# A change to a kernel

A Trainium2 kernel in Tile. Each change is traced through the code before it is run; then its result is given, and at the end why.

## The inputs

The reference program's inputs, by name, type and shape:

~~~text
L0_attn_hidden_states: float32 [4, 256, 512]
L0_attn_Wq: float32 [512, 512]
L0_attn_Wk: float32 [128, 512]
L0_attn_Wv: float32 [128, 512]
L0_attn_Wo: float32 [512, 512]
L0_ffn_w_gate: float32 [8, 170, 64]
L0_ffn_w_up: float32 [8, 170, 64]
L0_ffn_w_down: float32 [8, 64, 170]
L1_attn_Wq: float32 [512, 512]
L1_attn_Wk: float32 [512, 512]
L1_attn_Wv: float32 [512, 512]
L1_attn_Wo: float32 [512, 512]
L1_ffn_qweight: int32 [64, 512]
L1_ffn_qzeros: int32 [4, 64]
L1_ffn_scales: float16 [4, 512]
L1_ffn_g_idx: int32 [512]
L1_ffn_bias: float16 [512]
L2_attn_Wq: float32 [512, 512]
L2_attn_Wk: float32 [512, 128]
L2_attn_Wv: float32 [512, 128]
L2_attn_Wo: float32 [512, 512]
L2_ffn_w1: float32 [1792, 512]
L2_ffn_w1_scale: float32 [14, 4]
L2_ffn_w3: float32 [1792, 512]
L2_ffn_w3_scale: float32 [14, 4]
L2_ffn_w2: float32 [512, 1792]
L2_ffn_w2_scale: float32 [4, 14]
L3_attn_Wq: float32 [512, 512]
L3_attn_Wk: float32 [512, 128]
L3_attn_Wv: float32 [512, 128]
L3_attn_Wo: float32 [512, 512]
L3_ffn_U1: float32 [512, 128]
L3_ffn_V1: float32 [128, 2752]
L3_ffn_U2: float32 [1376, 128]
L3_ffn_V2: float32 [128, 512]
L3_ffn_b1: float32 [2752]
L3_ffn_b2: float32 [512]
~~~

## The kernel

This version passes the check below. Parts that the changes do not touch are left out, as marked.

~~~python
import math
from contextlib import ExitStack
import numpy as np
import concourse.bass as bass
import concourse.tile as tile
from concourse import mybir
from concourse.masks import make_identity
F32 = mybir.dt.float32
F32R = mybir.dt.float32r
BF16 = mybir.dt.bfloat16
F16 = mybir.dt.float16
I32 = mybir.dt.int32
# ... lines 13 to 17 left out
P = 128
D = 512
NB = 4
S = 256
NH = 32
# ... lines 23 to 26 left out
KROWS = 105
# ... lines 28 to 84 left out
def prep(inp):
    f = {k: np.asarray(v) for k, v in inp.items()}
    wall, where = [], {}
    def add(name, arr):
        where[name] = (sum(a.shape[0] for a in wall), arr.shape[0])
        wall.append(np.ascontiguousarray(arr, dtype=arr.dtype))
# ... lines 91 to 129 left out
    wd = f["L0_ffn_w_down"]
# ... lines 131 to 133 left out
        for i, d0, n in segs:
# ... lines 135 to 165 left out
    sd = np.zeros((P, 11, 8), np.float32)
    for t, segs in enumerate(L0_TILES):
        row = 0
        for i, d0, n in segs:
# ... lines 170 to 172 left out
    rowc = np.zeros((9, 2, S), np.float32)
    for j, cut in enumerate(CUTS):
        rowc[j, 0] = (np.arange(S) < cut)
        rowc[j, 1] = np.where(np.arange(S) >= cut, -BIG, 0.0)
    rowc[6:, 1] = 1.0
    a["rowc"] = np.concatenate([np.zeros((96, 512), np.float32), rowc.reshape(9, 512)])
    m32 = np.where(np.arange(32)[None, :] > np.arange(32)[:, None], -BIG, 0.0).astype(np.float32)
    a["m32"] = np.ascontiguousarray(np.tile(m32, (1, 4)))
    a["shq"] = ((np.arange(P) % 8) * 4).astype(np.int32).reshape(P, 1)
    a["shz"] = np.tile((np.arange(8) * 4).astype(np.int32), (4, 64))
    a["gid"] = np.arange(4, dtype=np.float32).reshape(4, 1)
# ... lines 184 to 186 left out
    return a, where
class Builder:
    def __init__(self, ctx, tc, A, where, out, nlayers=4):
        self.tc, self.nc, self.A, self.where, self.out = tc, tc.nc, A, where, out
        self.ctx = ctx
# ... lines 192 to 198 stand in the diff
        self.ps = pool("ps", space=PSUM)
        self.dr = pool("dr", space=DRAM)
    def uid(self, s):
        self.n += 1
        return f"{s}_{self.n}"
    def t(self, tag, shape, dtype, bufs):
        return self.sb.tile(shape, dtype, tag=tag, name=self.uid(tag), bufs=bufs)
    def p(self, tag, bufs, shape=(P, 512), dtype=F32):
# ... lines 207 to 285 stand in the diff
        nc.gpsimd.tensor_tensor(dst[:, 1, :], src, dst[:, 0, :], ALU.subtract)
    def wtile(self):
        return self.t("w", [P, 2, 512], F32R, self.NW)
    def piece(self, name, j, scale=None):
# ... lines 290 to 296 stand in the diff
                st.rearrange("p (a b) -> p a b", a=4),
                st.rearrange("p (a b) -> p a b", a=4),
                scale.unsqueeze(2).broadcast_to([P, 4, 128]),
                ALU.mult,
            )
        w = self.wtile()
        self.split(w, st)
        return w
    def mac(self, out, lw, rw, first, last):
# ... lines 306 to 311 left out
        for n, (i, j) in enumerate(combos):
            nc.tensor.matmul(out, lw[i], rw[j], start=first and n == 0, stop=last and n == len(combos) - 1)
    def norm(self, b, xs):
        nc = self.nc
        mv = self.t("mv", [P, 2, 2], F32, 2)
        for i in range(2):
            st6 = self.t("st6", [P, 6], F32, 2)
            nc.vector.bn_stats(st6, xs[i])
            nc.vector.bn_aggr(mv[:, i, :], st6)
        v = self.t("nv", [P, 2], F32, 2)
        y = self.t("ny", [P, 2], F32, 2)
        z = self.t("nz", [P, 2], F32, 2)
        nc.vector.tensor_scalar(v, mv[:, :, 1], EPS, None, ALU.add)
        yi = y.bitcast(I32)
        nc.vector.tensor_scalar(yi, v.bitcast(I32), 1, None, ALU.logical_shift_right)
        nc.vector.tensor_scalar(yi, yi, -1.0, float(0x5F3759DF), ALU.mult, ALU.add)
        for _ in range(3):
            nc.vector.tensor_tensor(z, y, y, ALU.mult)
            nc.vector.scalar_tensor_tensor(z, z, -0.5, v, ALU.mult, ALU.mult)
            nc.vector.scalar_tensor_tensor(y, z, 1.5, y, ALU.add, ALU.mult)
        xT = self.xT[b // 2]
        for i in range(2):
            xn = self.fwork()
            nc.vector.tensor_scalar(xn, xs[i], mv[:, i, 0:1], y[:, i : i + 1], ALU.subtract, ALU.mult)
            pt = self.mm()
            for kt in range(4):
                nc.tensor.transpose(pt[:, kt * P : (kt + 1) * P], xn[:, kt * P : (kt + 1) * P], self.ident)
            sl = slice((b % 2) * S + i * P, (b % 2) * S + (i + 1) * P)
            pt3 = pt.rearrange("p (k t) -> p k t", k=4)
            nc.scalar.copy(xT[:, 0, :, sl], pt3)
            nc.vector.tensor_tensor(xT[:, 1, :, sl], pt3, xT[:, 0, :, sl], ALU.subtract)
    def xt(self, pair, kt, sl=slice(0, 512)):
        return (self.xT[pair][:, 0, kt, sl], self.xT[pair][:, 1, kt, sl])
    @staticmethod
    def wk(w, kt):
# ... lines 347 to 360 stand in the diff
            t23 = t2.rearrange("p (b s) -> p b s", b=2)
            nc.vector.tensor_tensor(q3, ps3, cos[:, None, :].broadcast_to([P, 2, S]), ALU.mult)
            nc.vector.tensor_tensor(t23[0:64], ps3[64:128], sin[64:128, None, :].broadcast_to([64, 2, S]), ALU.mult)
            nc.vector.tensor_tensor(t23[64:128], ps3[0:64], sin[0:64, None, :].broadcast_to([64, 2, S]), ALU.mult)
            nc.vector.tensor_tensor(q, q, t2, ALU.add)
        nc.scalar.copy(pr[:, 0, :], q)
        nc.gpsimd.tensor_tensor(q, q, pr[:, 0, :], ALU.subtract)
        nc.vector.tensor_copy(pr[:, 1, :], q)
        nc.vector.tensor_tensor(pr[:, 2, :], q, pr[:, 1, :], ALU.subtract)
        for b in range(2):
            nc.sync.dma_start(dst[b], pr[:, :, b * S : (b + 1) * S])
    def project(self, layer, pair, W):
        nc = self.nc
        nk = 4 if layer == 1 else 1
        qd = self.dr.tile([3, P, 2, 4, S], BF16, tag="qd", name=self.uid("qd"), bufs=2)
        kd = self.dr.tile([2, nk, 3, P, S], BF16, tag=f"kd{nk}", name=self.uid("kd"), bufs=2)
        for kind, n in (("k", nk), ("q", 4)):
            for r in range(n):
                ps = self.mm()
                for kt in range(4):
                    self.mac(ps, self.wk(W[kind][r], kt), self.xt(pair, kt), kt == 0, kt == 3)
                if kind == "q":
                    dst = [qd[:, :, b, r, :].rearrange("c p s -> p c s") for b in range(2)]
                else:
                    dst = [kd[b, r].rearrange("c p s -> p c s") for b in range(2)]
                self.parts(layer, ps, dst)
        if layer != 1:
            ps = self.mm()
            for kt in range(4):
                self.mac(ps, self.wk(W["v"][0], kt), self.xt(pair, kt), kt == 0, kt == 3)
            vt = self.fwork()
            nc.scalar.copy(vt, ps)
            for b in (2 * pair, 2 * pair + 1):
# ... lines 394 to 400 stand in the diff
            if layer != 1:
                nc.tensor.transpose(pv[:, 0:P], vt[:, bb * S + kt * P : bb * S + (kt + 1) * P], self.ident)
                pv5 = pv[:, 0:P].rearrange("p (h c d) -> p h c d", h=2, d=16)
                for h in range(2):
                    nc.scalar.copy(V[0][:, kt, h, :, 16 * h : 16 * h + 16], pv5[:, h])
            else:
                tok = slice(bb * S + kt * P, bb * S + (kt + 1) * P)
                for k4 in range(4):
                    w = W["v"][k4]
                    self.mac(pv, self.xt(b // 2, k4, tok), (w[:, 0, :], w[:, 1, :]), k4 == 0, k4 == 3)
                pv5 = pv.rearrange("p (t h c d) -> p t h c d", t=4, h=2, d=16)
                for t in range(4):
                    for h in range(2):
                        nc.scalar.copy(V[t][:, kt, h, :, 16 * h : 16 * h + 16], pv5[:, t, h])
    class Unit:
        pass
    def unit_load(self, layer, b, rh, qd, kd):
        nc = self.nc
        u = self.Unit()
# ... lines 420 to 428 stand in the diff
                        u.K[r][p0 : p0 + 16 * n].rearrange("p g s -> p (g s)"),
                        src[None].broadcast_to([n, 16, 8 * S]),
                    )
        for p0, n in ((0, 3), (48, 2), (80, 1)):
            nc.sync.dma_start(
                u.Q[p0 : p0 + 16 * n],
                qd[0:n, :, bb, 2 * rh : 2 * rh + 2].rearrange("c (d g) r s -> (c d) g r s", g=8),
            )
        return u
    def unit_max(self, u):
        nc = self.nc
        Q, K, causal = u.Q, u.K, u.causal
        m = self.t("m", [P, 2, 16], F32, 2)
        kr0 = KROWS - 3
        for qt in range(2):
            nkey = P if (causal and qt == 0) else S
            nh = 512 // nkey
            for h0 in range(0, 16, nh):
                ps = self.sc()
                for j in range(nh):
                    g, r = divmod(h0 + j, 2)
# ... lines 450 to 456 stand in the diff
                    )
                ps3 = ps.rearrange("p (h k) -> p h k", k=nkey)
                if causal:
                    for i in range(4):
                        k0 = nkey - P + i * 32
# ... lines 462 to 470 left out
                nc.vector.tensor_reduce(m[:, qt, h0 : h0 + nh], ps3, AX.X, ALU.max, negate=True)
                yield
# ... lines 473 to 479 left out
        for qt in range(2):
# ... lines 481 to 484 left out
    def unit_values(self, u):
        nc = self.nc
        Q, K, V, causal = u.Q, u.K, u.V, u.causal
# ... lines 488 to 504 left out
        for half in range(2):
# ... lines 506 to 538 left out
            else:
                for tt in range(2):
                    pts = []
                    for c in range(4):
                        g = half * 4 + c
                        ps = self.sc()
                        for kt in range(2):
                            nc.tensor.matmul(
                                ps[:, kt * S : (kt + 1) * S],
                                K[tt][0:KROWS, g, kt * P : (kt + 1) * P],
                                Q[0:KROWS, g, tt, :],
# ... lines 550 to 553 left out
                        yield
                    for kt in range(2):
                        for c in range(4):
                            avmm(
                                c,
                                av[half][:, tt * S : (tt + 1) * S],
                                V[2 * u.rh + tt][:, kt, half, c, :],
                                pts[c][:, kt * S : (kt + 1) * S],
                                kt == 0,
                                kt == 1,
                            )
        num = self.work()
        nc.scalar.copy(num, av[0])
        rc = self.t("rc", [P, 16, 2], F32, 2)
        for half in range(2):
            sums = self.work()
            nc.vector.transpose(sums, av[half])
            d4 = sums.rearrange("p (b h s) -> p b h s", b=16, h=2)
            nc.vector.reciprocal(rc[:, :, half : half + 1], d4[:, :, 1 - half, 0:1])
        nc.vector.copy_predicated(num, self.hmask.broadcast_to([P, 512]), av[1])
        rx = self.work()
        nc.vector.tensor_copy(
            rx.rearrange("p (b h s) -> p b h s", b=16, h=2), rc.unsqueeze(3).broadcast_to([P, 16, 2, 16])
        )
        rt = self.work()
        nc.vector.transpose(rt, rx)
        nc.vector.tensor_tensor(num, num, rt, ALU.mult)
# ... lines 581 to 619 stand in the diff
            w = W["o"][r]
            self.mac(ps, (lhs(r, 0), lhs(r, 1)), (w[:, 0, :], w[:, 1, :]), r == 0, r == 3)
        s_out(qt, ps)
    def gated(self, pg, pu, tscale, bg=None, bu=None):
        nc = self.nc
        th = self.fwork()
        h = self.fwork()
        if bg is None:
            nc.scalar.activation(th, pg, AF.Tanh, scale=tscale)
            nc.vector.scalar_tensor_tensor(h, th, 1.0, pg, ALU.add, ALU.mult)
            nc.vector.tensor_tensor(h, h, pu, ALU.mult)
        else:
            nc.scalar.activation(th, pg, AF.Tanh, scale=tscale, bias=bg[1])
            z = self.fwork()
            nc.scalar.activation(z, pg, AF.Identity, bias=bg[0])
            nc.vector.scalar_tensor_tensor(h, th, 1.0, z, ALU.add, ALU.mult)
            nc.vector.scalar_tensor_tensor(h, pu, bu, h, ALU.add, ALU.mult)
        hs = self.t("hs", [P, 2, 512], F32R, self.NH)
        self.split(hs, h)
        return hs
    def silu_inplace(self, i):
        nc = self.nc
# ... lines 642 to 648 stand in the diff
            for tt in range(4):
                i = pair * 4 + tt
                ps = self.mm()
                n = len(wd)
                for j in range(n):
                    h = hs[pair][j]
                    sl = slice(tt * P, (tt + 1) * P)
                    self.mac(ps, (h[:, 0, sl], h[:, 1, sl]), wd[j], j == 0, j == n - 1)
                if chunk_first:
                    nc.scalar.activation(self.f[i], ps, AF.Copy if isinstance(cf, float) else AF.Identity, scale=cf)
                else:
# ... lines 660 to 665 stand in the diff
        for i in range(q):
            b = a + (n - a) // (q - i)
            out.append(range(a, b))
            a = b
        return out
    def ffn0(self):
        nc, A = self.nc, self.A
        ones = self.c.tile([P, P], F32, tag="ones", name="ones")
        nc.vector.memset(ones, 1.0)
        base = {}
        thr = self.c.tile([P, 3, 3], F32, tag="thr", name="thr")
        acc = self.t("acc3", [P, 6], F32, 1)
        nc.vector.memset(acc, 0.0)
        raw = {}
        for n, name in enumerate(("wg0", "wu0", "wd0s")):
# ... lines 681 to 687 stand in the diff
                )
                halves.append(r)
            pt = self.mm()
            nc.vector.tensor_tensor(acc[:, 2 * n : 2 * n + 1], acc[:, 2 * n : 2 * n + 1], acc[:, 2 * n + 1 : 2 * n + 2], ALU.add)
            nc.tensor.matmul(pt[:, 0:1], ones, acc[:, 2 * n : 2 * n + 1], start=True, stop=True)
            nc.vector.tensor_scalar(thr[:, n, 0:1], pt[:, 0:1], 1.0 / 87040.0, None, ALU.mult)
# ... lines 694 to 706 stand in the diff
        chunks = self.chunks(11, self.CH)
        for ci, ch in enumerate(chunks):
            wd, hs = [], [[], []]
            for t in ch:
                w = self.wtile()
                for n in range(2):
                    wv = w[:, n, :].rearrange("p (k m) -> p k m", k=4)
                    row = 0
                    for k, d0, cnt in L0_TILES[t]:
                        for kt in range(4):
# ... lines 717 to 729 stand in the diff
                    st3, st3, self.sgn[:, 32 + t * 8 : 40 + t * 8].unsqueeze(2).broadcast_to([P, 8, 64]), ALU.mult
                )
                a = self.fwork()
                nc.vector.tensor_scalar(a, st, thr[:, 2, 2:3], None, ALU.is_lt)
                if len(wd) % 2 == 0:
                    wd2 = self.wtile()
                d = wd2[:, len(wd) % 2, :]
                nc.vector.scalar_tensor_tensor(d, st, thr[:, 2, 1:2], a, ALU.is_gt, ALU.subtract)
                wd.append((d[:nrow],))
                for pair in range(2):
                    pg, pu = self.mm(), self.mm()
                    for kt in range(4):
                        self.mac(pg[:nrow], (w[:, 0, kt * P : kt * P + nrow],), self.xt(pair, kt), kt == 0, kt == 3)
                    for kt in range(4):
                        self.mac(pu[:nrow], (w[:, 1, kt * P : kt * P + nrow],), self.xt(pair, kt), kt == 0, kt == 3)
                    th = self.fwork()
                    h = self.fwork()
                    nc.scalar.activation(th[:nrow], pg[:nrow], AF.Tanh, scale=thr[:nrow, 0, 1:2])
                    nc.vector.scalar_tensor_tensor(h[:nrow], th[:nrow], 1.0, pg[:nrow], ALU.add, ALU.mult)
                    nc.vector.tensor_tensor(h[:nrow], h[:nrow], pu[:nrow], ALU.mult)
# ... lines 750 to 761 stand in the diff
        zii = zi.bitcast(I32)[:4]
        nc.vector.tensor_tensor(
            zii.rearrange("p (a b) -> p a b", b=8),
            qz.unsqueeze(2).broadcast_to([4, 64, 8]),
            shzi[:4].rearrange("p (a b) -> p a b", b=8),
# ... lines 767 to 773 stand in the diff
        nc.vector.tensor_copy(zs[:, 1, :], s16)
        gi = self.fwork().bitcast(I32)[:4]
        nc.sync.dma_start(gi, A["gi"].broadcast_to([4, 512]))
        gf = self.fwork()[:4]
        gn = self.fwork()[:4]
        nc.vector.tensor_copy(gf, gi)
        nc.vector.tensor_scalar(gn, gf, 0.0, 4.0, ALU.is_lt, ALU.mult)
        nc.vector.tensor_tensor(gf, gf, gn, ALU.add)
# ... lines 782 to 799 stand in the diff
            )
            nc.vector.tensor_tensor(qii, qii, shq.broadcast_to([P, 512]), ALU.logical_shift_right)
            nc.vector.tensor_scalar(qii, qii, 15, None, ALU.bitwise_and)
            pz, psc = self.mm(), self.mm()
            nc.tensor.matmul(pz, oh[:, kt * P : (kt + 1) * P], zs[:, 0, :], start=True, stop=True)
            nc.tensor.matmul(psc, oh[:, kt * P : (kt + 1) * P], zs[:, 1, :], start=True, stop=True)
            qf = self.fwork()
            nc.vector.tensor_copy(qf, qii)
            nc.vector.tensor_tensor(qf, qf, pz, ALU.subtract)
            w16 = self.fwork().bitcast(F16)[:, :512]
            nc.vector.tensor_tensor(w16, qf, psc, ALU.mult)
            if kt % 2 == 0:
                w2 = self.wtile()
            w = w2[:, kt % 2, :]
            nc.vector.tensor_copy(w, w16)
            ws.append(w)
        for i in range(8):
# ... lines 817 to 825 stand in the diff
        nc.sync.dma_start(
            sc.rearrange("p a b c -> p (a b c)"),
            A["s2"].rearrange("a b c -> (a b c)")[None, :].broadcast_to([P, 168]),
        )
        chunks = self.chunks(14, self.CH)
        for ci, ch in enumerate(chunks):
            hs, wd = [[], []], []
            for ft in ch:
                w1 = self.piece("w13", 2 * ft, sc[:, 0, ft, :])
                w3 = self.piece("w13", 2 * ft + 1, sc[:, 1, ft, :])
                for pair in range(2):
                    pg, pu = self.mm(), self.mm()
                    for kt in range(4):
                        self.mac(pg, self.wk(w1, kt), self.xt(pair, kt), kt == 0, kt == 3)
# ... lines 840 to 864 stand in the diff
        ztt = self.wtile().bitcast(F32)
        zt = [ztt[:, i, :] for i in range(2)]
        chunks = self.chunks(11, self.CH)
        chunks = [range(0, 2), range(2, 4), range(4, 6), range(6, 8), range(8, 10), range(10, 11)]
        for ci, ch in enumerate(chunks):
            hs = [[], []]
            for ft in ch:
                if ft % 2 == 0:
                    v1 = self.piece("fv1", ft // 2)
                o = (ft % 2) * 2
                for pair in range(2):
                    pg, pu = self.mm(), self.mm()
                    self.mac(pg, self.wk(v1, o), pr[pair], True, True)
                    self.mac(pu, self.wk(v1, o + 1), pr[pair], True, True)
# ... lines 879 to 884 stand in the diff
                ps = self.mm()
                for j, ft in enumerate(ch):
                    h = hs[pair][j]
                    self.mac(ps, self.wk(u2, ft % 4), (h[:, 0, :], h[:, 1, :]), j == 0, j == len(ch) - 1)
                if ci == 0:
                    nc.scalar.copy(zt[pair], ps)
                else:
                    nc.vector.tensor_tensor(zt[pair], ps, zt[pair], ALU.add)
        v2 = self.piece("fv2", 0)
        for pair in range(2):
            z = self.t("at", [P, 2, 512], F32R, 2)
            self.split(z, zt[pair])
            for tt in range(4):
                i = pair * 4 + tt
# ... lines 899 to 959 stand in the diff
    arrays, where = prep(inputs)
    nc = _bacc.Bacc("TRN2", target_bir_lowering=False, num_devices=1)
    A, feed = {}, {}
    for k, v in arrays.items():
        v = np.ascontiguousarray(v)
        feed[f"in_{k}_dram"] = v
        A[k] = nc.dram_tensor(f"in_{k}_dram", v.shape, mybir.dt.from_np(v.dtype), kind="ExternalInput").ap()
    out = nc.dram_tensor("out_0_dram", (1024, 512), F32, kind="ExternalOutput").ap()
    with tile.TileContext(nc) as tc, ExitStack() as ctx:
        Builder(ctx, tc, A, where, out).run()
    r = _run(nc, [feed], core_ids=[0])
    return r.results[0]["out_0_dram"].reshape(4, 256, 512)
~~~

## The check

Each version is built for the chip and then run in the instruction-level simulator with its race detector on. The run must end, and the outputs must be finite and agree with the reference within bounds. A version can fail by a data race, a semaphore race, a deadlock, NaN or inf, wrong values, a read of memory that it has not written, or a refusal by the build. The simulator fills memory that was never written with NaN and refuses most reads of bytes that still belong to an earlier tile. Tile gives a tile its slot at its first write; tiles of one tag take their slots in the order in which the code first writes them, while other ready work may be reordered; a deadlock over slots is found when the kernel is built.

## Change 1, to the kernel above

~~~diff
--- before.py
+++ after.py
@@ -192,7 +192,9 @@
         self.nl = nlayers
         self.n = 0
         self.nu = 0
-        self.NW, self.NP, self.NWK, self.NH, self.CH, self.NFK, self.NX, self.NAT = 10, 6, 4, 5, 2, 4, 2, 2
+        self.NW, self.NP, self.NWK, self.NH, self.CH, self.NFK, self.NX, self.NAT = 9, 6, 4, 4, 2, 4, 3, 2
+        self.NST, self.NPR = 2, 2
+        self.PORTION = [[14] * 5, [8] * 5, [15] * 5, [6] * 5]
         pool = lambda name, bufs=1, **k: ctx.enter_context(tc.tile_pool(name=name, bufs=bufs, **k))
         self.c = pool("const")
         self.sb = pool("sb")
@@ -207,79 +209,54 @@
         return self.ps.tile(list(shape), dtype, tag=tag, name=self.uid(tag), bufs=bufs)
     def work(self):
         return self.t("wk", [P, 512], F32, self.NWK)
-    def xtile(self):
-        return self.t("xw", [P, 2, D], F32, self.NX)
     def fwork(self):
         return self.t("fk", [P, 512], F32, self.NFK)
     def sc(self):
         return self.p("sc", 3)
     def mm(self):
         return self.p("mm", 3)
+    def ct(self, name, shape, dtype=F32):
+        return self.c.tile(shape, dtype, tag=name, name=name)
     def consts(self):
-        nc, c, A = self.nc, self.c, self.A
-        def ct(name, shape, dtype=F32):
-            return c.tile(shape, dtype, tag=name, name=name)
-        self.xd = [A["x"]] + [self.dr.tile([1024, D], F32, tag=f"xd{i}", name=f"xd{i}", bufs=1) for i in range(3)]
-        self.sd = [self.dr.tile([1024, D], F32, tag=f"sd{i}", name=f"sd{i}", bufs=1) for i in range(4)]
+        nc, A, ct = self.nc, self.A, self.ct
         self.ident = ct("ident", [P, P])
         make_identity(nc, self.ident)
         self.identb = ct("identb", [P, P], BF16)
         nc.vector.tensor_copy(self.identb, self.ident)
-        self.rope = ct("rope", [P, 4, S])
-        nc.sync.dma_start(self.rope, A["rope"])
+        self.rope = ct("rope", [P, 2, S])
         self.m32 = ct("m32", [32, 128], BF16)
-        st = self.t("st", [P, 512], F32, 2)
+        st = self.t("st", [P, 512], F32, self.NST)
         nc.sync.dma_start(st[:32, :128], A["m32"])
         nc.vector.tensor_copy(self.m32, st[:32, :128])
         self.hmask = ct("hmask", [P, 1], I32)
         nc.sync.dma_start(self.hmask, A["hmask"])
-        rowc = self.t("st", [P, 512], F32, 2)
+        rowc = self.t("st", [P, 512], F32, self.NST)
         nc.sync.dma_start(rowc[:KROWS, :], A["rowc"])
-        self.NQ = 2
-        self.Q = [ct(f"Q{i}", [P, 8, 2, S], BF16) for i in range(self.NQ)]
-        self.Kc = [ct(f"K{i}", [P, 8, S], BF16) for i in range(2)]
-        self.Vc = [ct(f"V{i}", [P, 2, 2, 4, 32], F32) for i in range(4)]
-        for i in range(self.NQ):
+        self.kc = [self.dr.tile([9, 8 * S], BF16, tag=f"kc{i}", name=f"kc{i}", bufs=1) for i in range(2)]
+        for i in range(2):
+            r = self.t("K", [P, 8, S], BF16, 4)
+            if i == 1:
+                nc.vector.memset(rowc[96:102, S:], 0.0)
+            nc.vector.tensor_copy(r[96:105], rowc[96:105, None, S:].broadcast_to([9, 8, S]))
+            nc.sync.dma_start(self.kc[i], r[96:105].rearrange("p g s -> p (g s)"))
+        self.Q = [ct(f"Q{i}", [P, 8, 2, S], BF16) for i in range(2)]
+        for q in self.Q:
             nc.vector.tensor_copy(
-                self.Q[i][96:105].rearrange("p g r s -> p (g r) s"),
-                rowc[96:105, None, 0:S].broadcast_to([9, 16, S]),
+                q[96:105].rearrange("p g r s -> p (g r) s"), rowc[96:105, None, 0:S].broadcast_to([9, 16, S])
             )
-        for v in self.Vc:
+        self.Vs = [ct(f"V{i}", [P, 2, 2, 4, 32], F32) for i in range(8)]
+        for v in self.Vs:
             nc.gpsimd.memset(v, 1.0)
-        self.krows(self.Kc, True, rowc)
         self.sgn = ct("sgn", [P, 120])
         nc.sync.dma_start(self.sgn, A["sgn"])
-        self.epsz = ct("epsz", [P, 1])
-        nc.vector.memset(self.epsz, 0.0)
-    def krows(self, tiles, causal, rowc=None):
-        nc = self.nc
-        if rowc is None:
-            rowc = self.t("st", [P, 512], F32, 2)
-            nc.sync.dma_start(rowc[:KROWS, :], self.A["rowc"])
-        if not causal:
-            nc.vector.memset(rowc[96:102, S:], 0.0)
-        for k in tiles:
-            nc.vector.tensor_copy(k[96:105], rowc[96:105, None, S:].broadcast_to([9, 8, S]))
-    def kv(self, layer):
-        nc = self.nc
-        if layer != 1:
-            if layer == 2:
-                self.krows(self.Kc, True)
-            self.K = lambda b, rh: [self.Kc[b % 2]] * 2
-            self.V = lambda b: [self.Vc[b]] * 4
-            return
-        ex = [self.t("hs", [P, 2, 512], F32R, self.NH) for _ in range(4)]
-        k2 = [e.bitcast(BF16).rearrange("p a (g s) -> p (a g) s", s=S) for e in ex[:2]]
-        v2 = []
-        for e in ex[2:]:
-            e = e.bitcast(F32)
-            nc.gpsimd.memset(e, 1.0)
-            v2 += [e[:, a, :].rearrange("p (k h c d) -> p k h c d", k=2, h=2, c=4) for a in range(2)]
-        self.krows(self.Kc + k2, False)
-        ks = [self.Kc, k2]
-        vs = [self.Vc, v2]
-        self.K = lambda b, rh: ks[rh]
-        self.V = lambda b: vs[b % 2]
+    def ktile(self, causal):
+        k = self.t("K", [P, 8, S], BF16, 4)
+        self.nc.sync.dma_start(k[96:105].rearrange("p g s -> p (g s)"), self.kc[0 if causal else 1])
+        return k
+    def V(self, layer, b):
+        if layer == 1:
+            return self.Vs[4 * (b % 2) : 4 * (b % 2) + 4]
+        return [self.Vs[(b + 4) % 8 if layer == 2 else b]] * 4
     def split(self, dst, src):
         nc = self.nc
         nc.scalar.copy(dst[:, 0, :], src)
@@ -290,7 +267,7 @@
         nc = self.nc
         i0, n = self.where[name]
         assert j < n
-        st = self.t("st", [P, 512], F32, 2)
+        st = self.t("st", [P, 512], F32, self.NST)
         nc.sync.dma_start(st, self.A["wall"][i0 + j])
         if scale is not None:
             nc.vector.tensor_tensor(
@@ -347,14 +324,13 @@
         return (w[:, 0, kt * P : (kt + 1) * P], w[:, 1, kt * P : (kt + 1) * P])
     def parts(self, layer, ps, dst):
         nc = self.nc
-        pr = self.t("pr", [P, 3, 512], BF16, 2)
+        pr = self.t("pr", [P, 3, 512], BF16, self.NPR)
         q = self.fwork()
         if layer == 1:
             nc.scalar.copy(q, ps)
         else:
-            ti = 2 if layer == 2 else 0
-            cos = self.rope[:, ti, :]
-            sin = self.rope[:, ti + 1, :]
+            cos = self.rope[:, 0, :]
+            sin = self.rope[:, 1, :]
             ps3 = ps.rearrange("p (b s) -> p b s", b=2)
             q3 = q.rearrange("p (b s) -> p b s", b=2)
             t2 = self.fwork()
@@ -394,7 +370,7 @@
                 self.values(layer, b, W, vt)
         return qd, kd
     def values(self, layer, b, W, vt):
-        nc, V = self.nc, self.V(b)
+        nc, V = self.nc, self.V(layer, b)
         bb = b % 2
         for kt in range(2):
             pv = self.sc()
@@ -420,9 +396,14 @@
         u.layer, u.b, u.rh, u.causal = layer, b, rh, layer != 1
         bb = b % 2
         self.nu += 1
-        u.Q, u.K, u.V = self.Q[self.nu % self.NQ], self.K(b, rh), self.V(b)
-        if rh == 0 or not u.causal:
-            for r in range(1 if u.causal else 2):
+        u.Q, u.V = self.Q[self.nu % 2], self.V(layer, b)
+        if rh == 1 and u.causal:
+            u.K = self.lastK
+        else:
+            n = 1 if u.causal else 2
+            u.K = [self.ktile(u.causal) for _ in range(n)] * (3 - n)
+            self.lastK = u.K
+            for r in range(n):
                 for p0, part, n in ((0, 0, 3), (48, 1, 2), (80, 2, 1)):
                     src = kd[bb, 0 if u.causal else 2 * rh + r, part].rearrange("(d g) s -> d (g s)", g=8)
                     nc.sync.dma_start(
@@ -450,7 +431,7 @@
                     nc.tensor.matmul(
                         ps[:, j * nkey : (j + 1) * nkey],
                         Q[0:kr0, g, r, qt * P : (qt + 1) * P],
-                        K[r][0:kr0, g, 0:nkey],
+                        K[r % len(K)][0:kr0, g, 0:nkey],
                         start=True,
                         stop=not causal,
                         skip_group_check=True,
@@ -581,39 +562,6 @@
         u.at = self.t("at", [P, 2, 512], F32R, self.NAT)
         self.split(u.at, num)
         yield
-    def attention(self, layer, units, W, s_out, between):
-        def both(ga, gb):
-            a = b = True
-            while a or b:
-                if b:
-                    b = next(gb, 0) is None
-                if a:
-                    a = next(ga, 0) is None
-        live = {}
-        def load(n):
-            if n < len(units):
-                b, rh = units[n]
-                if n in between:
-                    between[n]()
-                live[n] = self.unit_load(layer, b, rh, *self.scratch[b // 2])
-        load(0)
-        load(1)
-        for _ in self.unit_max(live[0]):
-            pass
-        for n in range(len(units)):
-            b, rh = units[n]
-            nxt = self.unit_max(live[n + 1]) if n + 1 < len(units) else iter(())
-            both(nxt, self.unit_values(live[n]))
-            load(n + 2)
-            if rh == 1:
-                att = [live[n - 1].at, live[n].at]
-                for qt in range(2):
-                    self.oproj(
-                        W,
-                        qt,
-                        lambda r, hl: att[r // 2][:, hl, (r % 2) * S + qt * P : (r % 2) * S + (qt + 1) * P],
-                        lambda q, ps: s_out(b, q, ps),
-                    )
     def oproj(self, W, qt, lhs, s_out):
         ps = self.sc()
         for r in range(4):
@@ -642,7 +590,6 @@
         th = self.fwork()
         nc.scalar.activation(th, self.f[i], AF.Tanh)
         nc.vector.scalar_tensor_tensor(self.f[i], th, 1.0, self.f[i], ALU.add, ALU.mult)
-        self.combine(i)
     def down(self, hs, wd, chunk_first, chunk_last, cf):
         nc = self.nc
         for pair in range(2):
@@ -660,6 +607,7 @@
                     nc.vector.scalar_tensor_tensor(self.f[i], ps, cf, self.f[i], ALU.mult, ALU.add)
                 if chunk_last:
                     self.silu_inplace(i)
+                yield
     def chunks(self, n, k):
         q = -(-n // k)
         out, a = [], 0
@@ -681,7 +629,7 @@
             halves = []
             rows = 64 if n < 2 else P
             for i in range(2 if n < 2 else 1):
-                r = self.wtile().bitcast(F32).rearrange("p a b -> p (a b)")[:, :680]
+                r = self.t("hs", [P, 2, 512], F32R, self.NH).bitcast(F32).rearrange("p a b -> p (a b)")[:, :680]
                 nc.sync.dma_start(r, A[name][:, i * 680 : i * 680 + 680])
                 nc.vector.tensor_reduce(
                     acc[:rows, 2 * n + i : 2 * n + i + 1], r[:rows], AX.X, ALU.add, apply_absolute_value=True
@@ -694,13 +642,17 @@
             nc.vector.tensor_scalar(thr[:, n, 1:2], thr[:, n, 0:1], 0.5, None, ALU.mult)
             nc.vector.tensor_scalar(thr[:, n, 2:3], thr[:, n, 0:1], -0.5, None, ALU.mult)
             if n < 2:
-                for r in halves:
+                T = self.wtile().bitcast(BF16).rearrange("p a b -> p (a b)")[:, :1360]
+                for h, r in enumerate(halves):
                     for c0 in (0, 340):
                         a = self.fwork()[:, :340]
                         rr = r[:, c0 : c0 + 340]
                         nc.vector.tensor_scalar(a, rr, thr[:, n, 2:3], None, ALU.is_lt)
-                        nc.vector.scalar_tensor_tensor(rr, rr, thr[:, n, 1:2], a, ALU.is_gt, ALU.subtract)
-                base[n] = [r.rearrange("p (j o) -> p j o", o=170) for r in halves]
+                        o = h * 680 + c0
+                        nc.vector.scalar_tensor_tensor(
+                            T[:, o : o + 340], rr, thr[:, n, 1:2], a, ALU.is_gt, ALU.subtract
+                        )
+                base[n] = T.rearrange("p (j o) -> p j o", o=170)
         cf = self.c.tile([P, 1], F32, tag="cf0", name="cf0")
         nc.vector.tensor_tensor(cf, thr[:, 0, 0:1], thr[:, 1, 0:1], ALU.mult)
         nc.vector.scalar_tensor_tensor(cf, cf, 0.25, thr[:, 2, 0:1], ALU.mult, ALU.mult)
@@ -717,13 +669,13 @@
                             jj = (2 * kt) ^ k
                             nc.scalar.activation(
                                 wv[:, kt, row : row + cnt],
-                                base[n][jj // 4][:, jj % 4, d0 : d0 + cnt],
+                                base[n][:, jj, d0 : d0 + cnt],
                                 AF.Identity,
                                 scale=self.sgn[:, kt * 8 + k : kt * 8 + k + 1],
                             )
                         row += cnt
                     nrow = row
-                st = self.t("st", [P, 512], F32, 2)
+                st = self.t("st", [P, 512], F32, self.NST)
                 nc.sync.dma_start(st, A["wd0"][t])
                 st3 = st.rearrange("p (k o) -> p k o", k=8)
                 nc.vector.tensor_tensor(
@@ -750,12 +702,13 @@
                     h2 = self.t("hs", [P, 2, 512], F32R, self.NH)
                     self.split(h2[:nrow], h[:nrow])
                     hs[pair].append(h2[:nrow])
-            self.down(hs, wd, ci == 0, ci == len(chunks) - 1, cf)
+                    yield
+            yield from self.down(hs, wd, ci == 0, ci == len(chunks) - 1, cf)
     def ffn1(self):
         nc, A = self.nc, self.A
         qz = self.fwork().bitcast(I32)[:4, :64]
         nc.sync.dma_start(qz, A["qz"])
-        shz = self.t("st", [P, 512], F32, 2)
+        shz = self.t("st", [P, 512], F32, self.NST)
         shzi = shz.bitcast(I32)
         nc.sync.dma_start(shzi[:4], A["shz"])
         zi = self.fwork()
@@ -767,7 +720,7 @@
             ALU.logical_shift_right,
         )
         nc.vector.tensor_scalar(zii, zii, 15, None, ALU.bitwise_and)
-        zs = self.wtile()[:4]
+        zs = self.t("hs", [P, 2, 512], F32R, self.NH)[:4]
         nc.vector.tensor_scalar(zs[:, 0, :], zii, 1.0, None, ALU.add)
         s16 = self.fwork().bitcast(F16)[:4, :512]
         nc.sync.dma_start(s16, A["sc1"])
@@ -782,18 +735,18 @@
         nc.vector.tensor_scalar(gf, gf, 0.0, 3.0, ALU.max, ALU.min)
         gid = self.t("gid", [4, 1], F32, 1)
         nc.sync.dma_start(gid, A["gid"])
-        ohb = self.wtile()
+        ohb = self.t("hs", [P, 2, 512], F32R, self.NH)
         oh = ohb[:4, 0, :]
         nc.vector.tensor_scalar(oh, gf, gid, None, ALU.is_equal)
         shq = self.t("shq", [P, 1], I32, 1)
         nc.sync.dma_start(shq, A["shq"])
-        bias = self.wtile().bitcast(F32)[:, 1, :]
+        bias = self.fwork()
         b16 = self.fwork().bitcast(F16)[:, :512]
         nc.sync.dma_start(b16, A["bias1"].broadcast_to([P, 512]))
-        nc.vector.tensor_copy(bias, b16)
+        nc.vector.tensor_scalar(bias, b16, 0.5, None, ALU.mult)
         ws = []
         for kt in range(4):
-            qi = self.t("st", [P, 512], F32, 2)
+            qi = self.t("st", [P, 512], F32, self.NST)
             qii = qi.bitcast(I32)
             nc.sync.dma_start(
                 qii, A["qw"][kt * 16 : kt * 16 + 16, None, :].broadcast_to([16, 8, 512])
@@ -817,9 +770,9 @@
             ps = self.mm()
             for kt in range(4):
                 self.mac(ps, self.xt(i // 4, kt, slice((i % 4) * P, (i % 4 + 1) * P)), (ws[kt],), kt == 0, kt == 3)
-            nc.vector.tensor_tensor(self.f[i], ps, bias, ALU.add)
-            nc.gpsimd.tensor_scalar(self.f[i], self.f[i], 0.5, None, ALU.mult)
+            nc.vector.scalar_tensor_tensor(self.f[i], ps, 0.5, bias, ALU.mult, ALU.add)
             self.silu_inplace(i)
+            yield
     def ffn2(self):
         nc, A = self.nc, self.A
         sc = self.c.tile([P, 3, 14, 4], F32, tag="s2", name="s2")
@@ -840,25 +793,27 @@
                     for kt in range(4):
                         self.mac(pu, self.wk(w3, kt), self.xt(pair, kt), kt == 0, kt == 3)
                     hs[pair].append(self.gated(pg, pu, 0.5))
+                    yield
             for ft in ch:
                 w2 = self.piece("w2", ft, sc[:, 2, ft, :])
                 wd.append((w2[:, 0, :], w2[:, 1, :]))
-            self.down(hs, wd, ci == 0, ci == len(chunks) - 1, 0.25)
+            yield from self.down(hs, wd, ci == 0, ci == len(chunks) - 1, 0.25)
     def ffn3(self):
         nc, A = self.nc, self.A
         b1 = self.c.tile([P, 2, 12], F32, tag="b1", name="b1")
         nc.sync.dma_start(b1.rearrange("p a b -> p (a b)"), A["b1"])
         b1h = self.c.tile([P, 12], F32, tag="b1h", name="b1h")
         nc.vector.tensor_scalar(b1h, b1[:, 0, :], 0.5, None, ALU.mult)
-        b2 = self.wtile().bitcast(F32)[:, 0, :]
+        b2 = self.fwork()
         nc.sync.dma_start(b2, A["b2"].broadcast_to([P, 512]))
+        nc.gpsimd.tensor_scalar(b2, b2, 0.5, None, ALU.mult)
         u1 = self.piece("fu1", 0)
         pr = []
         for pair in range(2):
             ps = self.mm()
             for kt in range(4):
                 self.mac(ps, self.wk(u1, kt), self.xt(pair, kt), kt == 0, kt == 3)
-            t = self.t("hs", [P, 2, 512], F32R, self.NH)
+            t = self.wtile()
             nc.scalar.copy(t[:, 0, :], ps)
             nc.vector.tensor_tensor(t[:, 1, :], ps, t[:, 0, :], ALU.subtract)
             pr.append((t[:, 0, :], t[:, 1, :]))
@@ -879,6 +834,7 @@
                     hs[pair].append(
                         self.gated(pg, pu, 0.5, (b1[:, 0, ft : ft + 1], b1h[:, ft : ft + 1]), b1[:, 1, ft : ft + 1])
                     )
+                    yield
             if ci % 2 == 0:
                 u2 = self.piece("fu2", ci // 2)
             for pair in range(2):
@@ -899,61 +855,117 @@
                 ps = self.mm()
                 sl = slice(tt * P, (tt + 1) * P)
                 self.mac(ps, (z[:, 0, sl], z[:, 1, sl]), (v2[:, 0, :], v2[:, 1, :]), True, True)
-                nc.vector.scalar_tensor_tensor(self.f[i], ps, 0.5, b2, ALU.mult, ALU.add)
-                nc.gpsimd.tensor_scalar(self.f[i], self.f[i], 0.5, None, ALU.mult)
+                nc.vector.scalar_tensor_tensor(self.f[i], ps, 0.25, b2, ALU.mult, ALU.add)
                 self.silu_inplace(i)
+                yield
+    def xtile(self):
+        return self.t("xw", [P, D], F32, self.NX)
     def run(self):
         nc = self.nc
+        self.xd = [self.A["x"]] + [
+            self.dr.tile([1024, D], F32, tag=f"xd{i}", name=f"xd{i}", bufs=1) for i in range(3)
+        ]
+        self.sd = [self.dr.tile([1024, D], F32, tag=f"sd{i}", name=f"sd{i}", bufs=1) for i in range(4)]
         self.consts()
-        self.xT = [self.c.tile([P, 2, 4, 512], F32R, tag=f"xT{i}", name=f"xT{i}") for i in range(2)]
-        self.f = [self.c.tile([P, 512], F32, tag=f"f{i}", name=f"f{i}") for i in range(8)]
-        last = self.nl - 1
+        self.xT = [self.ct(f"xT{i}", [P, 2, 4, 512], F32R) for i in range(2)]
+        self.f = [self.ct(f"f{i}", [P, 512]) for i in range(8)]
+        nl, last = self.nl, self.nl - 1
         for b in range(4):
             xs = []
             for i in range(2):
-                xw = self.xtile()[:, 0, :]
+                xw = self.xtile()
                 nc.sync.dma_start(xw, self.xd[0][(2 * b + i) * P : (2 * b + i + 1) * P, :])
                 xs.append(xw)
             self.norm(b, xs)
-        for l in range(self.nl):
-            self.xs = {}
-            def s_out(b, qt, ps):
-                i = 2 * b + qt
+        Ws = [{} for _ in range(nl)]
+        scratch = {}
+        self.xs = {}
+        ready = [False] * nl
+        def load(l, kind):
+            n = self.where[f"{kind}{l}"][1]
+            Ws[l][kind] = [self.piece(f"{kind}{l}", j) for j in range(n)]
+        def proj(l, pair):
+            if pair == 0 and l != 1:
+                nc.sync.dma_start(self.rope, self.A["rope"][:, 2:4] if l == 2 else self.A["rope"][:, 0:2])
+            if pair == 0 or l == 1:
+                for kind in "kqv" if l != 1 else "kq":
+                    load(l, kind)
+            if l == 1 and pair == 0:
+                load(l, "v")
+            scratch[l, pair] = self.project(l, pair, Ws[l])
+        def combine(l, i, ps=None):
+            xw = self.xtile()
+            rows = slice(i * P, (i + 1) * P)
+            nc.sync.dma_start(xw, self.xd[l][rows, :])
+            t = self.fwork()
+            if ps is None:
+                nc.sync.dma_start(t, self.sd[l][rows, :])
+                nc.gpsimd.tensor_tensor(t, t, self.f[i], ALU.mult)
+            else:
+                nc.vector.tensor_tensor(t, ps, self.f[i], ALU.mult)
+            nc.gpsimd.tensor_tensor(xw, xw, t, ALU.add)
+            dst = self.out if l == last else self.xd[l + 1]
+            nc.sync.dma_start(dst[rows, :], xw)
+            self.xs[i] = xw
+            if l < last and i % 2 == 1:
+                self.norm(i // 2, [self.xs[i - 1], self.xs[i]])
+        def s_out(l, i, ps):
+            if ready[l]:
+                combine(l, i, ps)
+            else:
                 t = self.work()
                 nc.scalar.copy(t, ps)
                 nc.sync.dma_start(self.sd[l][i * P : (i + 1) * P, :], t)
-            def combine(i):
-                xw = self.xtile()
-                nc.sync.dma_start(xw[:, 0, :], self.xd[l][i * P : (i + 1) * P, :])
-                nc.sync.dma_start(xw[:, 1, :], self.sd[l][i * P : (i + 1) * P, :])
-                nc.gpsimd.tensor_tensor(xw[:, 1, :], xw[:, 1, :], self.f[i], ALU.mult)
-                nc.gpsimd.tensor_tensor(xw[:, 0, :], xw[:, 0, :], xw[:, 1, :], ALU.add)
-                dst = self.out if l == last else self.xd[l + 1]
-                nc.sync.dma_start(dst[i * P : (i + 1) * P, :], xw[:, 0, :])
-                self.xs[i] = xw[:, 0, :]
-                if l < last and i % 2 == 1:
-                    self.norm(i // 2, [self.xs[i - 1], self.xs[i]])
-            self.combine = combine
-            self.kv(l)
-            W = {}
-            self.scratch = [None, None]
-            def proj(pair):
-                if pair == 0 or l == 1:
-                    for kind in "kqv" if l != 1 else "kq":
-                        n = self.where[f"{kind}{l}"][1]
-                        W[kind] = [self.piece(f"{kind}{l}", j) for j in range(n)]
-                self.scratch[pair] = self.project(l, pair, W)
-                if pair == 0:
-                    for kind in "vo" if l == 1 else "o":
-                        W[kind] = [self.piece(f"{kind}{l}", j) for j in range(4)]
-            def vals(b):
-                if l == 1:
-                    self.values(l, b, W, None)
-            proj(0)
-            vals(0)
-            between = {2: lambda: (proj(1), vals(1)), 4: lambda: vals(2), 6: lambda: vals(3)}
-            self.attention(l, [(b, rh) for b in range(4) for rh in range(2)], W, s_out, between)
-            (self.ffn0, self.ffn1, self.ffn2, self.ffn3)[l]()
+        def both(ga, gb):
+            a = b = True
+            while a or b:
+                if b:
+                    b = next(gb, 0) is None
+                if a:
+                    a = next(ga, 0) is None
+        units = [(l, b, rh) for l in range(nl) for b in range(4) for rh in range(2)]
+        live = {}
+        def load_unit(n):
+            if n < len(units):
+                l, b, rh = units[n]
+                live[n] = self.unit_load(l, b, rh, *scratch[l, b // 2])
+        ffn = None
+        proj(0, 0)
+        load_unit(0)
+        load_unit(1)
+        for _ in self.unit_max(live[0]):
+            pass
+        for n, (l, b, rh) in enumerate(units):
+            k = n % 8
+            nxt = self.unit_max(live[n + 1]) if n + 1 < len(units) else iter(())
+            if l == 1 and rh == 0:
+                self.values(1, b, Ws[1], None)
+            both(nxt, self.unit_values(live[n]))
+            if k == 0:
+                proj(l, 1)
+                load(l, "o")
+                ffn = (self.ffn0, self.ffn1, self.ffn2, self.ffn3)[l]()
+            if k < 5:
+                for _ in range(self.PORTION[l][k]):
+                    next(ffn, None)
+            if k == 5:
+                for _ in ffn:
+                    pass
+                ready[l] = True
+                for i in range(4):
+                    combine(l, i)
+            if rh == 1:
+                att = [live[n - 1].at, live[n].at]
+                for qt in range(2):
+                    self.oproj(
+                        Ws[l],
+                        qt,
+                        lambda r, hl: att[r // 2][:, hl, (r % 2) * S + qt * P : (r % 2) * S + (qt + 1) * P],
+                        lambda q, ps: s_out(l, 2 * b + q, ps),
+                    )
+            if k == 6 and l < last:
+                proj(l + 1, 0)
+            load_unit(n + 2)
 def kernel(**inputs):
     import concourse.bacc as _bacc
     from concourse.bass_utils import run_bass_kernel_spmd as _run
~~~

### Trace

1. Hunks in order.
- Pool numbers: `NW` 10→9 (tag `w`), `NH` 5→4 (`hs`), `NX` 2→3 (`xw`), and new `NST`, `NPR`, `PORTION`.
- `consts`: `rope` halves to two planes, `Kc` is removed, DRAM `kc[0..1]` and tag `K` (4 bufs) are added, and `Vs` has 8 tiles.
- `kv`/`krows` are replaced by `ktile` and `V(layer, b)`.
- `parts`, `values`, `unit_load`: rope planes 0/1, the new V and K; `unit_max` takes `K[r % len(K)]`.
- `attention` is removed and its loop moves into `run`.
- The ffn functions become generators. Raw halves, `zs` and `ohb` go to `hs`, the ternary table goes to one bf16 `w` tile per matrix, `bias` and `b2` go to `fk`, and ffn3's `pr` goes to `w`.
- `run`: one loop over 32 units. `proj(l, 1)` and `load(l, "o")` come at k=0, the ffn drain and combines at k=5, and `proj(l + 1, 0)` at k=6.

2. Are the K bias rows written before use? `rowc` 96:105 is copied to a `K` tile and stored to `kc[0]`; after `memset(rowc[96:102, S:], 0.0)` the same goes to `kc[1]`. `ktile` loads rows 96:105, and `unit_load` fills 0–47, 48–79 and 80–95, so 0:105 is covered. `for r in range(n)` fixes its range before the inner loop rebinds `n`. Layer 1 needs 2 K tiles per unit; at `load_unit(n + 2)` units n+1 and n+2 hold 4, which equals the bufs.

3. Does V get overwritten while in use? Layer 1, b=3 uses `Vs[4:8]`. At n=14 `project(2, 0)` writes `Vs[4]` and `Vs[5]`. Unit 15 (rh=1) reads `V[2 * u.rh + tt]`, that is `Vs[6]` and `Vs[7]`, so it is untouched. `project(2, 1)` at n=16 writes 6 and 7 after unit 15. Layer 3 writes `Vs[0..3]` while layer 2 uses 4–7. Closed.

4. Are the xT halves current? The combines at k=5 run `norm(0)` and `norm(1)`, which fill `xT[0]` before `proj(l + 1, 0)`. `norm(2)` at k=5 writes columns 0:256 of `xT[1]`; layer 1's `values(1, 3)` at n=14 reads columns 256:512. The data are disjoint. `norm(3)` follows unit 7, before `proj(l + 1, 1)`.

5. Generator counts. ffn0 yields 11·2 + 6·8 = 70 = 14·5. ffn1 yields 8, all at k=0. ffn2 yields 28 + 56 = 84; 75 are taken and the rest drain at k=5. ffn3 yields 22 + 8 = 30 = 6·5. A chunk holds at most 2·2 = 4 `hs` tiles, which is NH.

6. Tag `at` in ffn3: `z` of pair 0 is first written at k=3 while `at` of units 2 and 3 fill both slots. The `oproj` that frees them is later in the code but needs only `sc`, `wk` and `o`, none of which waits for `z`. It can go first, so no cycle arises.

7. Tag `fk` (4): ffn3 holds `b2` plus `th`, `h` and `z`, which is exactly 4; ffn1 holds `bias` plus short-lived ones. Both fit.

8. Space. Main printed tags, in bytes: w 36864, hs 16384, wk 8192, fk 8192, xw 6144, at 8192, st 4096, K 16384, Q 16384, Vs 16384, xT 32768, f 16384, pr 6144, sum 192512. Small constants add about 5 KB. The usable amount is about 208 KiB = 212992, as the Trainium skill's SBUF page puts it. Remaining tags such as the probability tiles are in omitted lines, so the exact total cannot be formed. Six 2 KiB tiles would still fit.

9. Tag `w`, 9 slots, layer 0. `proj(0, 0)` holds k 1 + q 4 + v 1 = 6. These are read again by `proj(0, 1)`, because `if pair == 0 or l == 1` skips a reload. Then `o` takes 4, the ffn0 tables 2, `w` 1 and `wd2` 1, giving 8. Fits.

10. Layer 0→1, n=6. `o` of layer 0 holds 4 until `oproj` at n=7. Layer 1 k takes 4, and the first q makes 9. Can it advance? The k projection needs only k, and since layer 1 reloads k for pair 1, those 4 release. The remaining q follow, are used and release, and then v 4 fit beside o 4. No `sc` tile in `project(1, 0)` depends on v, because `if layer != 1` skips it. This one advances.

11. Layer 1, n=8. v 4 + o 4 = 8, and ffn1 needs two `w2` tiles, 10 in all. The second waits until v's last read in `values(1, 3)` at n=14. What stands before that read in tag `sc`? The `oproj` at n=13 has `ready[1]` true, so its two PSUM tiles wait on `f[4]` and `f[5]`, hence on `w2`. The third `sc` slot is left, and `values` uses one `pv` at a time. On exact overlap tracking this advances, with no margin.

12. Layer 1→2, n=14 (k=6). `proj(2, 0)` loads in order `"kqv"`. Still live is layer 1's `o`, 4 tiles, last read by `oproj` at n=15 (`w = W["o"][r]`, r 0–3). k needs at least 1 (nk=1) and q 4, so 4+1+4 = 9 and every slot is taken. v is the tenth. Layer 2 does not reload for pair 1, so k and q are held until `proj(2, 1)` at n=16. The old order of k, q, v 6 beside o 4 matches the old NW of 10.

13. Can v's slot be freed by work moved ahead, as in step 10? Slots come free only from the n=15 `oproj` or from `proj(2, 1)`.
- `project(2, 0)` does `self.mac(ps, self.wk(W["v"][0], kt), ...)`, copies to `vt`, then calls `self.values(layer, b, W, vt)`. There `pv = self.sc()` is written by a transpose of `vt`. These `sc` tiles cannot be written without v.
- At n=15, `unit_values(15)` uses `ps = self.sc()`, and `oproj` begins with `ps = self.sc()`. Both are later in tag `sc`, whose first writes keep code order, so they wait behind `pv`.
- `proj(2, 1)` takes `mm` tiles after the v projection's `mm` tile, and reads `xT[1]` written by `norm(3)`, which itself follows the n=15 `oproj`.

The cycle is: v piece → slot of `o` → `oproj(15)` → `sc` order → `pv` → `vt` → v piece. No reordering opens it.

14. Layer 2→3 at n=22 has the same count, 4+1+4+1 = 10.

15. Weighing. Step 13's cycle is certain on every schedule, since it rests on tag order and a count of 10 against 9, and the build's slot allocation meets it before any run. Step 11 is only possible and of the same kind. Nothing printed gives a race or wrong values. Expected: the build finds a deadlock over slots of tag `w` at the start of layer 2's projection.

Verdict before the run: it deadlocks (chance of passing: 6 in 100).

### Result

The version deadlocked.

~~~text
DeadlockException: Deadlock detected!
Tile w_1502_6679 (needed by I-6680, InstTensorCopy from kernel.py::262) is waiting for a slot of tag 'w' of pool 'sb' (bufs=9); all of that tag's slots are held by w_1001_4749, w_1003_4754, w_1492_6654, w_1494_6659, w_1496_6664, w_1498_6669, w_1500_6674, w_997_4739, w_999_4744.
Tile st_1684_7566 (needed by I-7567, InstDMACopy from kernel.py::271) is waiting for a slot of tag 'st' of pool 'sb' (bufs=2); all of that tag's slots are held by st_1501_6677, st_1682_7561.
Tile K_1950_8978 (needed by I-8979, InstDMACopy from kernel.py::254) is waiting for a slot of tag 'K' of pool 'sb' (bufs=4); all of that tag's slots are held by K_1426_6388, K_1427_6390, K_1531_6845, K_1753_7945.
Tile xw_2236_10440 (needed by I-10441, InstDMACopy from kernel.py::899) is waiting for a slot of tag 'xw' of pool 'sb' (bufs=3); all of that tag's slots are held by xw_1590_7114, xw_1593_7133, xw_2234_10433.
If the tiles on a line above must be live at the same time, raise bufs= for their tag or give some of them another tag.
  line 980, in kernel: with tile.TileContext(nc) as tc, ExitStack() as ctx:
~~~

## Trying a fix

Steps 12 and 13 found this: `w_1502` is layer 2's v, behind layer 1's four `o` tiles (`w_997` to `w_1003`) and k plus q (`w_1492` to `w_1500`). Reloading for pair 1 lets k free its slot; the same edit covers step 14.

~~~diff
--- before.py
+++ after.py
@@ -888,7 +888,6 @@
             if pair == 0 and l != 1:
                 nc.sync.dma_start(self.rope, self.A["rope"][:, 2:4] if l == 2 else self.A["rope"][:, 0:2])
-            if pair == 0 or l == 1:
-                for kind in "kqv" if l != 1 else "kq":
-                    load(l, kind)
+            for kind in "kqv" if l != 1 else "kq":
+                load(l, kind)
             if l == 1 and pair == 0:
                 load(l, "v")
~~~

The k tile's last reader is now pair 0's k projection, which needs neither v nor `oproj`, so v gets its slot at n=14 and n=22. Pair 1's new tiles wait only on projections or on an earlier `oproj` that needs no `w` tile. No space is added, whereas `NW` 10 costs 4096 bytes. ffn3 reaches 9 `w` tiles exactly. The remaining risks are the space total with the omitted tags and a fault the deadlock hid in layers 2 or 3. Chance of passing: 72 in 100.

The patched version passed the check.

The run passed, but not on a chip. It bears out that releasing pair 0's pieces before v is written breaks the cycle, and the space total held. The edit frees the q tiles early as well as k, so the run does not show that k's release alone was enough. The patch cures the fault and gives up one saving: layers 0, 2 and 3 load and split six pieces again for pair 1. In the forecast, "needs no `w` tile" is loose to the point of false: `oproj` reads `W["o"][r]` and needs no new one.

## Why change 1 failed

Tile gives a tile its slot at its first write, and tiles of one tag are first written in code order. A piece beyond the tag's bufs therefore needs an earlier tile whose last reader does not wait for that piece. Before the change, `NW` was 10, enough for 4 `o` plus 6 new pieces, and `proj(0)` of the next layer came after the whole `attention` call, so after the last `oproj`.

On a chip. The build stops while the instructions are being ordered, so no program exists and nothing reaches a chip.

The trace in hindsight. The forecast before the run of change 1 was right, and steps 12 and 13 decided it. Step 8 could not form the space total, because tags stand in left-out lines. The `sc` link in step 13 is sound from the printed code but is not shown by the message.

The result settles steps 10 and 11: no layer 0 `o`, layer 1 v or `w2` tile is among the holders, so both places advanced. Step 11's demand, 4 + 4 + 2 = 10, still meets 9 slots in the patched version, which passes. Step 14's place was not reached in the first run; in the patched version its 10 tiles are no longer all live at once, since k's slot can be reused before v is written.

To carry over. When the next layer's projection is moved ahead of the last `oproj` of the current one, add the weights still to be reread to all the new pieces and compare with the tag's bufs. If the sum is over, check whether some tile can be released before the blocked piece is written, and whether the reader that frees a slot itself waits for that piece, through its data or through the order of any other tag that it draws from, in SBUF or PSUM.
